# A change to a kernel

A Trainium2 kernel in raw Bass. Each change is traced through the code before it is run; then its result is given, and at the end why.

## The inputs

From the reference program:

~~~python
kernel_name = 'mk_early_fusion_d1_tok_img512_r4_4e34ba'
~~~

The reference program's inputs, by name, type and shape:

~~~text
x: float32 [8, 518, 518, 3]
txt: float32 [8, 77, 128]
L0_tok_conv_w: float32 [16, 16, 15, 128]
L0_tok_conv_b: float32 [128]
L0_tok_gamma: float32 [128]
L0_tok_beta: float32 [128]
L0_tok_dense_w: float32 [128, 128]
L0_tok_dense_b: float32 [128]
L0_attn_W_in: float32 [128, 1536]
L0_attn_b_in: float32 [1536]
L0_attn_W_out: float32 [512, 128]
L0_attn_b_out: float32 [128]
L0_ffn_pos_w: float32 [128, 1, 3]
L0_ffn_pos_b: float32 [128]
L0_ffn_qkv_w: float32 [384, 128]
L0_ffn_qkv_b: float32 [384]
L0_ffn_wo_w: float32 [128, 128]
L0_ffn_wo_b: float32 [128]
~~~

## The kernel

This version passes the check below. Parts that the changes do not touch are left out, as marked.

~~~python
from contextlib import ExitStack
import concourse.bass as bass
from concourse import mybir
B, IMG, CH = 8, 518, 3
P, D = 16, 128
G = (IMG - P) // P + 1
TXT = 77
L = G * G + TXT
NT = (L + 127) // 128
NPT = G * G // 128
LP = NT * 128
LAST = L - (NT - 1) * 128
U = P + 2
UV = U * CH
KU = 2 * UV
NK = U // 2
HA, DK = 8, 64
NP = HA // 2
HF, DF = 8, 16
TOK_EPS, EPS = 1e-3, 1e-5
NEG = -2.0 ** 127
FAR = -2.0 ** 100
MASK = -1.0e9
SHIFTS = [(1, 1), (1, 0), (1, 2), (0, 1), (2, 1)]
Q_PARTS = [0, 0, 1, 1, 0, 2, 1, 2]
K_PARTS = [0, 1, 0, 1, 2, 0, 2, 1]
class Heap:
    def __init__(self, items=()):
        self.items = sorted(items)
    def push(self, item):
        a, lo, hi = self.items, 0, len(self.items)
        while lo < hi:
            mid = (lo + hi) // 2
            if a[mid] < item:
                lo = mid + 1
            else:
                hi = mid
        a.insert(lo, item)
    def pop(self):
        return self.items.pop(0)
    def __bool__(self):
        return bool(self.items)
    def first(self):
        return self.items[0]
HALF = 512
MAIN = 2 * HALF
TAIL = L - MAIN
TILES = HF * NT
BATCH = 4
BATCHES = TILES // BATCH
SLOTS = BATCH + 1
X_SLOTS = 2
STACKS = 3
QUARTER = TILES // 4
PB_SLOTS = 4
PT_SLOTS = 4
BANKS = 3
WG = [list(range(g, min(g + 4, NT))) for g in range(0, NT, 4)]
def pieces(i):
    width = min(128 * (i + 1), L)
    return [(a, min(a + HALF, width)) for a in range(0, width, HALF)]
def groups(i):
    return [[(k, hh) for k in range(i + 1)[2 * g:2 * g + 2] for hh in range(2)] for g in range((i + 2) // 2)]
def last_turn(i, j):
    return min(2 * j + 1, len(groups(i)) - 1)
def x_slot(c, i):
    return 0 if i == 0 else 1 + (c * (NPT - 1) + i - 1) % X_SLOTS
UNIT = [(c, p, i) for c in range(B) for p in range(NP) for i in range(NT)]
FILL = [(*u, j) for u in UNIT for j in range(len(pieces(u[2])))]
WIDE = [f for f in FILL if f[3] < 2]
TURNED = [(*u, g) for u in UNIT for g in range(len(groups(u[2])))]
UNIT_NO, FILL_NO, WIDE_NO, TURNED_NO = ({e: n for n, e in enumerate(x)} for x in (UNIT, FILL, WIDE, TURNED))
OTHER = [(c, i) for c in range(B) for i in range(1, NPT)]
STEP = 6.3
IMAGE = TILES * STEP
class Plan:
    def __init__(self):
        self.events, self.later, self.bank_of, self.use_of = {}, {}, {}, {}
    def add(self, engine, us, due, event, *behind, opens=None, closes=None, lag=0.12, long=False):
        assert event not in self.events, event
        self.events[event] = [engine, us, due, list(behind), opens, closes, lag, long]
    def arrange(self):
        events = self.events
        left, follow = {}, {}
        for e, (_g, _u, _d, behind, *_r) in events.items():
            behind = set(behind)
            left[e] = len(behind)
            for b in behind:
                assert b in events, (e, b)
                follow.setdefault(b, []).append(e)
        order = {g: [] for g in ("PE", "ACT", "DVE", "POOL", "SP")}
        ready = {g: Heap() for g in order}
        busy = {g: 0.0 for g in order}
# ... lines 94 to 99 left out
        while done < len(events):
            while soon and soon.first()[0] <= now + 1e-9:
                _t, _n, e = soon.pop()
                ready[events[e][0]].push((events[e][2], _n, e))
# ... lines 104 to 147 left out
            if soon:
                times.append(soon.first()[0])
            while tick and tick.first() <= now + 1e-9:
                tick.pop()
            if tick:
                times.append(tick.first())
            times = [t for t in times if t > now + 1e-9]
            assert times or done == len(events)
# ... lines 156 to 158 left out
def make_plan():
    plan = Plan()
    add = plan.add
    def group(event, us, due, evac, evac_us, *behind, evac_engine="ACT", evac_behind=()):
        add("PE", us, due, event, *behind, *evac_behind, opens=event)
        add(evac_engine, evac_us, due + 1.0, evac, event, *evac_behind, closes=event)
    for c in range(B):
# ... lines 166 to 189 left out
        for i in range(NPT):
            add("POOL", 0.38, due + 1, ("normal_t", c, i), ("newton_t", c))
        for g in range(2):
            group(("turn_z", c, g), 0.6, due + 2, ("copy_z", c, g), 0.59, *[("normal_t", c, i) for i in WG[g]],
                  evac_behind=[("resid", c - 1)] + [("turn_2", c - 1, gg) for gg in range(3)] if c else [])
            group(("dense", c, g), 1.2, due + 3, ("copy_h", c, g), 0.59, ("copy_z", c, g),
                  evac_behind=[("add_res", c - 1, g)] if c else [])
            add("POOL", 1.25, due + 4, ("bias_h", c, g), ("copy_h", c, g))
        add("SP", 0.1, due, ("load_txt", c), *([("add_res", c - 1, 2)] if c else []), lag=3.0)
        for i in range(NT):
# ... lines 200 to 203 left out
        for i in range(NT):
            add("POOL", 0.38, due + 6, ("normal_1", c, i), ("newton_1", c), *[("dense", c, g) for g in range(2)],
                *([("turn_2", c - 1, i // 4)] if c else []))
        for g, ts in enumerate(WG):
            group(("turn_1", c, g), 0.16 * len(ts), due + 7, ("copy_1", c, g), 0.15 + 0.11 * len(ts),
                  *[("normal_1", c, i) for i in ts],
                  evac_behind=[("proj", c - 1, NP - 1, s, gg) for s in range(3) for gg in range(3)] if c else [])
        add("POOL", 2.5, due + 30, ("resid", c), *[("normal_1", c, i) for i in range(NT)])
        add("POOL", 2.5, due + 30, ("resid_b", c), ("resid", c))
        fills = [f for f in FILL if f[0] == c]
        pace = 56 * STEP / len(fills)
        def fill_due(n):
            return c0 + 1 * STEP + n * pace
        last_fill = [f for f in fills if f[1] == NP - 1][-1]
        for p in range(NP):
# ... lines 219 to 236 left out
            for n in mine:
# ... lines 238 to 262 left out
                if diagonal:
                    J = j
                    if J:
                        add("POOL", 0.2, due + 3, ("gap", c, p, i), ("rowmax", *f))
                        add("ACT", 0.23, due + 3, ("correct", c, p, i), ("gap", c, p, i), ("exp_part", *f),
                            *([("scale", *two_ago)] if two_ago else []))
                        add("POOL", 0.45 if J == 1 else 0.65, due + 4, ("total", c, p, i), ("correct", c, p, i))
                    add("DVE", 0.16, due + 4, ("invert", c, p, i), ("total", c, p, i) if J else ("exp_part", *f),
                        *([("scale", *two_ago)] if two_ago else []))
                    work = sum(2 * ((zz - aa) * 0.00085 + 0.3) for aa, zz in pieces(i))
                    add("POOL", work, due + 5, ("scale", c, p, i), ("invert", c, p, i))
                    for g, blocks in enumerate(groups(i)):
                        m = TURNED_NO[c, p, i, g]
                        t_due = due + 8 + 2.0 * g
                        group(("turn_causal", c, p, i, g), 0.15 * len(blocks), t_due, ("copy_causal", c, p, i, g),
                              0.17 + 0.105 * len(blocks), ("scale", c, p, i),
                              evac_behind=[("sum_causal", *TURNED[m - PT_SLOTS])] if m >= PT_SLOTS else [])
                        add("PE", 0.165 * len(blocks), t_due + 2, ("sum_causal", c, p, i, g),
# ... lines 281 to 296 left out
        add("DVE", 0.2, due + 10, ("var_2", c), *[("stat_2", c, i) for i in range(NT)])
        add("ACT", 0.45, due + 10, ("ln_2", c), ("var_2", c))
        add("DVE", 1.0, due + 10, ("newton_2", c), ("ln_2", c), *([("normal_2", c - 1, NT - 1)] if c else []))
        for i in range(NT):
            add("POOL", 0.38, due + 11, ("normal_2", c, i), ("newton_2", c), ("resid", c), ("turn_1", c, i // 4))
        for g, ts in enumerate(WG):
            group(("turn_2", c, g), 0.16 * len(ts), due + 12, ("copy_2", c, g), 0.15 + 0.11 * len(ts),
                  *[("normal_2", c, i) for i in ts],
                  evac_behind=[("outp", c - 2, gg) for gg in range(3)] * (c >= 2) +
                  [("fv", c - 1, gg) for gg in range(3)] * (c >= 1))
        add("POOL", 2.5, due + 60, ("wo_add", c), *[("normal_2", c, i) for i in range(NT)])
        add("ACT", 1.1, due + 13, ("pos0", c), *[("copy_2", c, g) for g in range(3)],
            )
        add("DVE", 1.4, due + 14, ("pos1", c), ("pos0", c))
        add("DVE", 1.4, due + 14, ("pos2", c), ("pos1", c))
        for s in range(2):
            for g in range(3):
                group(("fqk", c, s, g), 1.15 if g < 2 else 0.3, due + 16, ("keep_f", c, s, g), 1.3 if g < 2 else 0.7,
                      ("pos2", c), evac_behind=[("scores", *last_fill), ("res", c, NT - 1)])
            add("POOL", 2.5, due + 17, ("split1", c, s), *[("keep_f", c, s, g) for g in range(3)])
            add("POOL", 1.3, due + 17, ("split2", c, s), ("split1", c, s))
            add("POOL", 2.5, due + 17, ("split3", c, s), ("split2", c, s))
        add("SP", 0.2, due + 18, ("save", c), *[("split3", c, s) for s in range(2)],
            *([("stack", c - 2, 3)] if c >= 2 else []), lag=6.0)
        for q in range(4):
            gone = 4 * c + q - STACKS
            add("SP", 1.3, due + 20 + q * QUARTER * STEP, ("stack", c, q), ("save", c),
                *([("logits", gone // 4, QUARTER * (gone % 4 + 1) - 1)] if gone >= 0 else []), lag=12.0)
        for g, ts in enumerate(WG):
            group(("fv", c, g), 0.3 * len(ts), due + 22, ("keep_v", c, g), 0.15 + 0.11 * len(ts), ("pos2", c),
                  evac_behind=[("sum_sparse", c - 1, BATCHES - 1, 2)] if c else [])
        for t in range(TILES):
            n = c * TILES + t
            def tile(back):
                return ((n - back) // TILES, (n - back) % TILES)
            due = s0 + t * STEP
            first = due - 2 * STEP
            add("PE", 0.5, first, ("logits", c, t), ("stack", c, t // QUARTER),
                *([("exp_all", *tile(1))] if n else []))
            add("DVE", 1.31, first, ("first", c, t), ("logits", c, t))
            add("DVE", 1.38, first, ("strike", c, t), ("first", c, t),
                *([("turn_sparse", *tile(3), 2)] if n >= 3 else []))
            add("POOL", 0.2, first, ("negate", c, t), ("first", c, t))
            add("ACT", 1.2, first, ("exp_all", c, t), ("strike", c, t), ("negate", c, t),
                *([("add", *tile(2))] if n >= 2 else []))
            add("DVE", 1.31, first, ("second", c, t), ("strike", c, t))
            add("DVE", 1.38, first, ("cut", c, t), ("second", c, t))
            add("POOL", 1.13, first + 5, ("mark", c, t), ("cut", c, t))
            add("POOL", 2.4, first + 6, ("add", c, t), ("mark", c, t), ("exp_all", c, t))
            for j, ks in enumerate(WG):
                prior = []
                if n >= SLOTS:
                    oc, ot = tile(SLOTS)
                    prior = [("sum_sparse", oc, ot // BATCH, 2)]
                group(("turn_sparse", c, t, j), 0.15 * len(ks), due + 0.5 * j, ("copy_sparse", c, t, j),
                      0.17 + 0.105 * len(ks), ("add", c, t),
                      *([("turn_sparse", c, t, j - 1)] if j else []), evac_behind=prior)
            if t % BATCH == BATCH - 1:
                b = t // BATCH
                for third in range(3):
                    add("PE", 0.93, due + 3 + third, ("sum_sparse", c, b, third),
                        *([("sum_sparse", c, b, third - 1)] if third else
                          [("copy_sparse", c, t - g, j) for g in range(BATCH) for j in range(3)] +
                          [("keep_v", c, g) for g in range(3)] +
                          ([("back", c, b - 1)] if b else [("back", c - 1, BATCHES - 1)] if c else [])),
                        opens=("sums_s", c, b), closes=(third == 2), long=True)
                add("ACT", 0.27, due + 6, ("stow", c, b), ("sum_sparse", c, b, 2),
                    *([("back", c, b - 1)] if b else [("back", c - 1, BATCHES - 1)] if c else []),
                    closes=("sums_s", c, b))
                group(("back", c, b), 0.17, due + 8, ("keep_o", c, b), 0.22, ("stow", c, b),
                      evac_behind=[("mix", c - 1)] if c else [])
        due = s0 + IMAGE + 3 * STEP
        add("DVE", 0.6, due, ("rden", c), *[("keep_o", c, b) for b in range(BATCHES)])
        add("POOL", 2.6, due, ("mix", c), ("rden", c), *([("pos2", c + 1)] if c + 1 < B else []))
        for g, ts in enumerate(WG):
            group(("turn_o", c, g), 0.16 * len(ts), due + 1, ("copy_o", c, g), 0.15 + 0.11 * len(ts), ("mix", c),
                  *[(k, c + 1, *r) for k, r in [("fqk", (s, gg)) for s in range(2) for gg in range(3)] +
                    [("fv", (gg,)) for gg in range(3)] if c + 1 < B])
            group(("outp", c, g), 0.3 * len(ts), due + 2, ("add_out", c, g), 0.15 + 0.14 * len(ts), ("copy_o", c, g),
                  evac_engine="DVE", evac_behind=[("wo_add", c)])
        add("SP", 0.2, due + 3, ("store", c), *[("add_out", c, g) for g in range(3)], lag=8.0)
    return plan
PLAN = make_plan()
ORDER = PLAN.arrange()
NTH = {}
# ... lines 382 to 386 left out
def nth(*event):
    return NTH[event]
def image_tile(c, t, back):
    return (c * TILES + t - back) // TILES, (c * TILES + t - back) % TILES
def build(nc, x, txt, conv_w, conv_b, gamma, beta, dense_w, dense_b, W_in, b_in, W_out, b_out,
          pos_w, pos_b, qkv_w, qkv_b, wo_w, wo_b, out):
    f32, bf16 = mybir.dt.float32, mybir.dt.bfloat16
    ALU = mybir.AluOpType
    ACT = mybir.ActivationFunctionType
    AX = mybir.AxisListType
    ctx = ExitStack()
    with ctx:
        def sb(name, shape, dt=f32):
            return ctx.enter_context(nc.sbuf_tensor(name, shape, dt))
        def sem(name):
            return ctx.enter_context(nc.semaphore(name))
# ... lines 403 to 415 left out
        WT = sb("WT", [D, 4, D])
        X = sb("X", [128, 1 + X_SLOTS, U * UV])
        XT = sb("XT", [128, NK * 128])
        Wp = sb("Wp", [D, 2, 3, 2 * DK])
        HN = sb("HN", [128, NPT, D])
        H = sb("H", [128, NT, D])
# ... lines 422 to 424 left out
        PB = sb("PB", [128, PB_SLOTS, 2, HALF])
        PBt = sb("PBt", [128, 2, TAIL])
        PTc = sb("PTc", [128, PT_SLOTS, HALF])
        OT = sb("OT", [128, NP, LP])
# ... lines 429 to 432 left out
        A = sb("A", [128, 3, L])
        E1 = sb("E1", [128, 2, L])
        PT = sb("PT", [128, SLOTS, LP])
        VF_W = NT * HF * (DF + 1)
        Vf = sb("Vf", [128, VF_W + 32 - (DF + 1)])
        spread = sb("spread", [128, 128])
        Os = sb("Os", [128, TILES, DF + 1])
        rden = sb("rden", [128, TILES])
        st = sb("st", [128, 3, NT, 6])
        mv = sb("mv", [128, 3, NT, 2])
# ... lines 443 to 453 left out
        rinv = sb("rinv", [128, 2, 2])
        top = sb("top", [128, 3, 16])
        negtop = sb("negtop", [128, 3])
        stage = stack[:, :, :, :, :].rearrange("p n a h t -> p (n a h t)").bitcast(f32)
        fold = stage[:, 0:5 * NK * D].rearrange("p (s t d) -> p s t d", s=5, t=NK)
# ... lines 459 to 468 left out
        LN = {"t": 0, "1": 1, "2": 2}
        def Vf_of(rows, k, h):
            o = (k * HF + h) * (DF + 1)
            return Vf[0:rows, o:o + 32]
        def chunk(c, p, i, j):
            if j == 2:
                return PBt[:, :, :]
            a, z = pieces(i)[j]
            return PB[:, WIDE_NO[c, p, i, j] % PB_SLOTS, :, 0:z - a]
        def span(g):
            return slice(HALF * g, min(HALF * g + HALF, LP))
        logit_ps = ctx.enter_context(nc.psum_tensor("logit_ps", [128, 3 * HALF], f32))
        score_ps = ctx.enter_context(nc.psum_tensor("score_ps", [128, 2 * HALF], f32))
        bank_ps = [ctx.enter_context(nc.psum_tensor(f"bank_ps{b}", [128, HALF], f32)) for b in range(BANKS)]
        score_v = score_ps[:, :].rearrange("p (h n) -> p h n", h=2)
        scratch = nc.dram_tensor("qk_parts", (2, 2, 3, D, LP), bf16, kind="Internal").ap()
# ... lines 485 to 526 left out
        split_done = sem("split_done")
        top8 = sem("top8")
        cut8 = sem("cut8")
        top16 = sem("top16")
        cut16 = sem("cut16")
        negated = sem("negated")
        logit_free = sem("logit_free")
        marked = sem("marked")
# ... lines 535 to 537 left out
        def bank(group):
            return bank_ps[PLAN.bank_of[group]]
        def claim(group):
            b, use = PLAN.bank_of[group], PLAN.use_of[group]
            if use > 0:
                nc.tensor.wait_ge(bank_free[b], use)
            return bank_ps[b]
        def done(group):
            return bank_done[PLAN.bank_of[group]]
        def free(group):
            return bank_free[PLAN.bank_of[group]]
        def filled(eng, group):
            eng.wait_ge(bank_done[PLAN.bank_of[group]], PLAN.use_of[group] + 1)
            return bank_ps[PLAN.bank_of[group]]
        def copied(eng, *of):
            for b in range(BANKS):
                uses = [PLAN.use_of[group] + 1 for group in of if PLAN.bank_of[group] == b]
                if uses:
                    eng.wait_ge(bank_free[b], max(uses))
        conv_v = conv_w.rearrange("h w c d -> w c h d")
        FIRST_LOADS, ALL_LOADS = 16, 18
# ... lines 559 to 561 left out
        def _(sp):
            def load(dst, src):
                sp.dma_start(dst, src).then_inc(w_loaded, 16)
# ... lines 565 to 578 left out
            for s, (du, dv) in enumerate(SHIFTS):
                for par in range(2):
                    ph0 = (par - du) % 2
                    t0 = (ph0 + du) // 2
                    for c in range(CH):
                        first = par * UV + dv * CH + c
                        sp.dma_start(fold[first:first + CH * (P - 1) + 1:CH, s, t0:t0 + P // 2, :],
                                     conv_v[:, CH * s + c, ph0::2, :]).then_inc(fold_loaded, 16)
            sp.dma_start(Wf[KU:KU + 1, 0, :], conv_b.rearrange("(o n) -> o n", o=1)).then_inc(fold_loaded, 16)
            x_flat = x.rearrange("b h w c -> b (h w c)")
            win_v = W_in.rearrange("c (p h s d) -> p s c h d", p=NP, h=2, s=3)
            def patches(b, row, rows, j0, j1, e0):
                start = x_flat[b].offset + (row * IMG * CH + j0 * P * CH - CH + e0)
                return bass.AP(x.tensor, start, [[P * CH, j1 - j0], [IMG * CH, rows], [1, UV - e0]])
# ... lines 593 to 662 left out
        def _(pool):
            nc.gpsimd.memset(stage[:, 0:5 * NK * D], 0.0).then_inc(zeroed, 1)
            nc.gpsimd.memset(Wf[:, 0, :], 0.0).then_inc(zeroed, 1)
            pool.wait_ge(zeroed, 2)
            nc.gpsimd.memset(ident[:, :], 0.0).then_inc(cleared, 1)
            nc.gpsimd.memset(mask_b[:, :], 0.0).then_inc(cleared, 1)
# ... lines 669 to 672 left out
            nc.gpsimd.memset(XT[:, 0:128], 1.0).then_inc(cleared, 1)
            pool.wait_ge(cleared, 7)
            nc.gpsimd.affine_select(out=ident[:, :], in_=ident[:, :], compare_op=ALU.not_equal, fill=1.0,
                                    base=0, pattern=[[-1, 128]], channel_multiplier=1).then_inc(consts, 1)
            nc.gpsimd.affine_select(out=mask_b[:, :], in_=mask_b[:, :], compare_op=ALU.is_ge, fill=MASK,
                                    base=0, pattern=[[-1, 128]], channel_multiplier=1).then_inc(consts, 1)
            pool.wait_ge(consts, 2)
            nc.gpsimd.tensor_copy(ident_b[:, :], ident[:, :]).then_inc(consts, 1)
            pool.wait_ge(fold_loaded, 16 * 31)
            nc.gpsimd.tensor_tensor(Wf[0:KU], fold[0:KU, 0], fold[0:KU, 1], ALU.add).then_inc(setup_g, 1)
            for s in range(2, 5):
                pool.wait_ge(setup_g, s - 1)
                nc.gpsimd.tensor_tensor(Wf[0:KU], Wf[0:KU], fold[0:KU, s], ALU.add).then_inc(setup_g, 1)
            pool.wait_ge(setup_g, 4)
            pool.wait_ge(setup_done, 4)
            small = [0]
            def settle(ins):
                ins.then_inc(total_g, 1)
                small[0] += 1
                pool.wait_ge(total_g, small[0])
            def rows_of(tile_row):
                return tile_row.unsqueeze(1)
            for e in ORDER["POOL"]:
                event, c, *of = e
                if event in ("normal_t", "normal_1", "normal_2"):
                    i, = of
                    k = LN[event[-1]]
                    pool.wait_ge(rstd_known[k], nth("newton_" + event[-1], c))
                    if event == "normal_1" and i == 0:
                        for g in range(2):
                            filled(pool, ("dense", c, g))
                    src = HN[:, i, :] if k == 0 else H[:, i, :] if k == 1 else H1[:, c % 2, i, :]
                    dst = HN[:, i, :] if k == 0 else X1[:, i, :]
                    nc.gpsimd.tensor_scalar(dst, src, rstd[:, k, i:i + 1], shift[:, k, i:i + 1], ALU.mult, ALU.add
                                            ).then_inc(normal[k], 1)
                elif event == "bias_h":
                    g, = of
                    copied(pool, ("dense", c, g))
                    rows = H[:, 4 * g:4 * g + 4, :]
                    nc.gpsimd.tensor_tensor(rows, rows, dbB[:, :].unsqueeze(1).broadcast_to((128, 4, D)), ALU.add
                                            ).then_inc(biased, 1)
                elif event == "resid":
                    pool.wait_ge(normal[1], max(nth("normal_1", c, i) for i in range(NT)))
                    nc.gpsimd.tensor_tensor(H[:, :, :], H[:, :, :], X1[:, :, :], ALU.add).then_inc(resid_x, 1)
                elif event == "resid_b":
                    pool.wait_ge(resid_x, c + 1)
                    nc.gpsimd.tensor_tensor(H[:, :, :], H[:, :, :],
                                            boutB[:, :].unsqueeze(1).broadcast_to((128, NT, D)), ALU.add
                                            ).then_inc(resid_done, 1)
                elif event == "gap":
                    p, i = of
                    s, J = UNIT_NO[c, p, i] % 2, len(pieces(i)) - 1
                    pool.wait_ge(rowmax, nth("rowmax", c, p, i, J))
                    nc.gpsimd.tensor_tensor(gaps[:, s, 0:J, :],
                                            negmax[:, s, J, :].unsqueeze(1).broadcast_to((128, J, 2)),
                                            negmax[:, s, 0:J, :], ALU.subtract).then_inc(gap_known, 1)
                elif event == "total":
                    p, i = of
                    s, J = UNIT_NO[c, p, i] % 2, len(pieces(i)) - 1
                    pool.wait_ge(corrected, nth("correct", c, p, i))
                    settle(nc.gpsimd.tensor_tensor(sums[:, s, 0:J, :], fix[:, s, 0:J, :], rowsum[:, s, 0:J, :],
                                                   ALU.mult))
                    if J == 2:
                        settle(nc.gpsimd.tensor_tensor(sums[:, s, 0, :], sums[:, s, 0, :], sums[:, s, 1, :], ALU.add))
                    nc.gpsimd.tensor_tensor(sums[:, s, 0, :], sums[:, s, 0, :], rowsum[:, s, J, :], ALU.add
                                            ).then_inc(totalled, 1)
                elif event == "scale":
                    p, i = of
                    s, J = UNIT_NO[c, p, i] % 2, len(pieces(i)) - 1
                    pool.wait_ge(inverted, nth("invert", c, p, i))
                    for j in range(J + 1):
                        w = chunk(c, p, i, j)
                        for hh in range(2):
                            by = fix[:, s, j, hh:hh + 1] if j < J else 1.0
                            last = nc.gpsimd.tensor_scalar(w[:, hh, :], w[:, hh, :], rinv[:, s, hh:hh + 1], by,
                                                           ALU.mult, ALU.mult)
                    last.then_inc(scaled, 1)
                elif event == "wo_add":
                    pool.wait_ge(normal[2], max(nth("normal_2", c, i) for i in range(NT)))
                    rows = H1[:, c % 2, :, :]
                    nc.gpsimd.tensor_tensor(rows, rows, woB[:, :].unsqueeze(1).broadcast_to((128, NT, D)), ALU.add
                                            ).then_inc(wo_added, 1)
                elif event == "split1":
                    s, = of
                    copied(pool, *[("fqk", c, s, g) for g in range(3)])
                    nc.gpsimd.tensor_tensor(qkf[:, s, :], qkf[:, s, :], parts[:, s, 0, :], ALU.subtract
                                            ).then_inc(split_g, 1)
                elif event == "split2":
                    s, = of
                    pool.wait_ge(split_g, nth("split1", c, s) + nth("split2", c, s) - 1)
                    nc.gpsimd.tensor_copy(parts[:, s, 1, :], qkf[:, s, :]).then_inc(split_g, 1)
                elif event == "split3":
                    s, = of
                    pool.wait_ge(split_g, nth("split1", c, s) + nth("split2", c, s))
                    nc.gpsimd.tensor_tensor(parts[:, s, 2, :], qkf[:, s, :], parts[:, s, 1, :], ALU.subtract
                                            ).then_inc(split_done, 1)
                elif event == "negate":
                    n = c * TILES + of[0]
                    pool.wait_ge(top8, n + 1)
                    nc.gpsimd.tensor_scalar(negtop[:, n % 3:n % 3 + 1], top[:, n % 3, 0:1], -1.0, 0.0,
                                            ALU.mult, ALU.add).then_inc(negated, 1)
                elif event == "mark":
                    n = c * TILES + of[0]
                    pool.wait_ge(cut16, n + 1)
                    nc.gpsimd.tensor_scalar(A[:, n % 3, :], A[:, n % 3, :], FAR / -NEG, FAR, ALU.mult, ALU.add
                                            ).then_inc(marked, 1)
                elif event == "add":
                    n = c * TILES + of[0]
                    pool.wait_ge(logit_free, n + 1)
                    pool.wait_ge(marked, n + 1)
                    nc.gpsimd.tensor_tensor(A[:, n % 3, :], A[:, n % 3, :], E1[:, n % 2, :], ALU.add
                                            ).then_inc(chosen, 1)
                elif event == "mix":
                    pool.wait_ge(rden_known, c + 1)
                    if c + 1 < B:
                        pool.wait_ge(pos_done, c + 2)
                    nc.gpsimd.tensor_tensor(Oc.rearrange("p t (h d) -> p h t d", h=HF),
                                            Os[:, :, 0:DF].rearrange("p (h t) d -> p h t d", h=HF),
                                            rden[:, :].rearrange("p (h t) -> p h t", h=HF).unsqueeze(3).broadcast_to(
                                                (128, HF, NT, DF)), ALU.mult).then_inc(mixed, 1)
        @block.tensor
        def _(pe):
            def chunks(start, width):
                cuts = [start] + [x for x in range(HALF, 3 * HALF, HALF) if start < x < start + width] + [start + width]
                return list(zip(cuts, cuts[1:]))
            def turn(where, srcs):
                for j, src in enumerate(srcs):
                    w = src.shape[-1]
                    last = nc.tensor.transpose(where[0:w, 128 * j:128 * j + 128], src, ident[:, :])
                return last
            pe.wait_ge(consts, 3)
            pe.wait_ge(setup_v, 3)
            nc.tensor.matmul(score_ps[:, 0:D], columns[:, 0, :], dW, start=True, stop=True)
            for q in range(NP):
                last = nc.tensor.matmul(score_ps[:, HALF:HALF + D], columns[:, 1 + q, :], Wo1[:, q, :],
                                        start=(q == 0), stop=(q == NP - 1))
            last.then_inc(setup_pe, 1)
            pe.wait_ge(w_loaded, 16 * ALL_LOADS)
            for s in range(4):
# ... lines 812 to 819 left out
            for e in ORDER["PE"]:
# ... lines 821 to 894 left out
                elif event == "turn_causal":
                    p, i, g = of
                    where = claim(e)
                    pe.wait_ge(scaled, nth("scale", c, p, i))
                    turn(where, [chunk(c, p, i, k // 4)[:, hh, 128 * (k % 4):min(128 * k + 128, L) - HALF * (k // 4)]
                                 for k, hh in groups(i)[g]]).then_inc(done(e), 1)
# ... lines 901 to 915 left out
                    if g == len(groups(i)) - 1:
                        last.then_inc(done(group), 1)
                elif event == "res":
                    t, = of
                    group = ("res", c, t // 4)
                    where = claim(group) if t % 4 == 0 else bank(group)
                    if t % 4 == 0:
                        copied(pe, *[("sums_c", c, NP - 1, tt) for tt in WG[t // 4]])
                    q0 = 128 * (t % 4)
                    for q in range(NP):
                        last = nc.tensor.matmul(where[:, q0:q0 + 128], OT[:, q, 128 * t:128 * t + 128], Wo1[:, q, :],
                                                start=(q == 0), stop=(q == NP - 1))
                    if t in (3, 7, 8):
                        last.then_inc(done(group), 1)
                elif event == "fqk":
                    s, g = of
                    where = claim(e)
                    pe.wait_ge(pos_done, c + 1)
                    cs = span(g)
                    nc.tensor.matmul(where[:, 0:cs.stop - cs.start], WT[:, s, :], xpT[:, cs], start=True, stop=True
                                     ).then_inc(done(e), 1)
                elif event == "fv":
                    g, = of
                    where = claim(e)
                    pe.wait_ge(pos_done, c + 1)
                    for q, i in enumerate(WG[g]):
                        last = nc.tensor.matmul(where[:, 128 * q:128 * q + 128], xpT[:, 128 * i:128 * i + 128],
                                                WT[:, 2, :], start=True, stop=True)
                    last.then_inc(done(e), 1)
                elif event == "logits":
                    t, = of
                    n = c * TILES + t
                    h, i = divmod(t, NT)
                    quarter = 4 * c + t // QUARTER
                    if t % QUARTER == 0:
                        pe.wait_ge(stacked[quarter % STACKS], 256 * (quarter // STACKS + 1))
                    if n > 0:
                        pe.wait_ge(logit_free, n)
                    for c0, c1 in chunks(0, L):
                        last = nc.tensor.matmul(logit_ps[:, c0:c1], stack[:, quarter % STACKS, 0, h % 2, 128 * i:128 * i + 128],
                                                stack[:, quarter % STACKS, 1, h % 2, c0:c1], start=True, stop=True)
                    last.then_inc(logit_done, 1)
                elif event == "turn_sparse":
                    t, j = of
                    n = c * TILES + t
                    where = claim(e)
                    if j == 0:
                        pe.wait_ge(chosen, n + 1)
                    turn(where, [A[:, n % 3, 128 * k:min(128 * k + 128, L)] for k in WG[j]]).then_inc(done(e), 1)
                elif event == "sum_sparse":
                    b, third = of
                    group = ("sums_s", c, b)
                    where = claim(group) if third == 0 else bank(group)
                    if third == 0:
                        copied(pe, *[("turn_sparse", c, BATCH * b + g, j) for g in range(BATCH) for j in range(3)])
                        if b == 0:
                            copied(pe, *[("fv", c, g) for g in range(3)])
                    for k in range(3 * third, 3 * third + 3):
                        rows = LAST if k == NT - 1 else 128
                        for g in range(BATCH):
                            t = BATCH * b + g
                            last = nc.tensor.matmul(where[32 * g:32 * g + 32, 0:128], Vf_of(rows, k, t // NT),
                                                    PT[0:rows, (c * TILES + t) % SLOTS, 128 * k:128 * k + 128],
                                                    start=(k == 0), stop=(k == NT - 1))
                    if third == 2:
                        last.then_inc(done(group), 1)
                elif event == "back":
                    b, = of
                    where = claim(e)
                    copied(pe, ("sums_s", c, b))
                    turn(where, [spread[:, :]]).then_inc(done(e), 1)
                elif event == "turn_o":
                    g, = of
                    where = claim(e)
                    pe.wait_ge(mixed, c + 1)
                    turn(where, [Oc[:, t, :] for t in WG[g]]).then_inc(done(e), 1)
                elif event == "outp":
# ... lines 993 to 1000 left out
        def _(act):
            nc.scalar.preload_act_table_set("natural_log_exp_and_others")
            for e in ORDER["ACT"]:
# ... lines 1004 to 1015 left out
                elif event in ("ln_t", "ln_1", "ln_2"):
# ... lines 1017 to 1020 left out
                    act.wait_ge(logged[k], nth(event, c))
                    nc.scalar.activation(guess[:, k, 0:n], guess[:, k, 0:n], ACT.Exp, scale=-0.5
                                         ).then_inc(guessed[k], 1)
                elif event == "copy_z":
# ... lines 1025 to 1045 left out
                elif event == "keep_p":
# ... lines 1047 to 1052 left out
                    if s < 2:
                        nc.scalar.activation(qk[:, s, cs], where[:, 0:cs.stop - cs.start], ACT.Identity,
                                             bias=bqkv[:, p, s:s + 1], scale=DK ** -0.5 if s == 0 else 1.0
                                             ).then_inc(free(group), 1)
                    else:
                        nc.scalar.copy(qk[:, 2, cs], where[:, 0:cs.stop - cs.start]).then_inc(free(group), 1)
                elif event == "exp_part":
# ... lines 1060 to 1070 left out
                    for hh in range(2):
                        last = nc.scalar.activation(w[:, hh, :], score_v[:, hh, 0:w.shape[-1]], ACT.Exp,
                                                    bias=negmax[:, u % 2, j, hh:hh + 1], scale=1.0,
                                                    accum_out=rowsum[:, u % 2, j, hh:hh + 1])
                    last.then_inc(score_free, 1)
                elif event == "correct":
# ... lines 1077 to 1079 left out
                    if u >= 2:
                        act.wait_ge(scaled, nth("scale", *UNIT[u - 2]))
                    nc.scalar.activation(fix[:, u % 2, 0:J, :], gaps[:, u % 2, 0:J, :], ACT.Exp
                                         ).then_inc(corrected, 1)
                elif event == "copy_causal":
                    p, i, g = of
                    group = ("turn_causal", c, p, i, g)
                    where = filled(act, group)
                    w = 128 * len(groups(i)[g])
                    rows = LAST if groups(i)[g][0][0] == NT - 1 else 128
                    nc.scalar.copy(PTc[0:rows, TURNED_NO[(c, *of)] % PT_SLOTS, 0:w], where[0:rows, 0:w]
                                   ).then_inc(free(group), 1)
                elif event == "place":
                    p, i = of
                    group = ("sums_c", c, p, i)
                    where = filled(act, group)
                    nc.scalar.copy(OT[:, p, 128 * i:128 * i + 128], where[:, 0:128]).then_inc(free(group), 1)
                elif event == "pos0":
                    copied(act, *[("turn_2", c, g) for g in range(3)])
                    nc.scalar.activation(xpT[:, 0:L], x2T[:, 0:L], ACT.Identity, bias=cols[:, 5:6],
                                         scale=posw1[:, 0:1]).then_inc(pos_first, 1)
                elif event == "keep_f":
                    s, g = of
                    group = ("fqk", c, s, g)
                    where = filled(act, group)
                    cs = span(g)
                    scale = D ** -0.5 if s == 0 else 1.0
                    nc.scalar.activation(qkf[:, s, cs], where[:, 0:cs.stop - cs.start], ACT.Identity,
                                         bias=fqkv[:, s:s + 1], scale=scale)
                    nc.scalar.activation(parts[:, s, 0, cs], where[:, 0:cs.stop - cs.start], ACT.Identity,
                                         bias=fqkv[:, s:s + 1], scale=scale).then_inc(free(group), 1)
                elif event == "keep_v":
                    g, = of
                    group = ("fv", c, g)
                    where = filled(act, group)
                    n = len(WG[g])
                    nc.scalar.copy(Vf[:, 0:VF_W].rearrange("p (t h e) -> p t h e", t=NT, h=HF)[:, WG[g][0]:WG[g][0] + n, :, 0:DF],
                                   where[:, 0:128 * n].rearrange("p (t h d) -> p t h d", t=n, h=HF)
                                   ).then_inc(free(group), 1)
                elif event == "exp_all":
                    n = c * TILES + of[0]
                    if n >= 2:
                        act.wait_ge(chosen, n - 1)
                    act.wait_ge(negated, n + 1)
                    act.wait_ge(cut8, n + 1)
                    nc.scalar.activation(E1[:, n % 2, :], logit_ps[:, 0:L], ACT.Exp,
                                         bias=negtop[:, n % 3:n % 3 + 1], scale=1.0).then_inc(logit_free, 1)
                elif event == "copy_sparse":
                    t, j = of
                    group = ("turn_sparse", c, t, j)
                    where = filled(act, group)
                    rows = LAST if j == len(WG) - 1 else 128
                    w = 128 * len(WG[j])
                    nc.scalar.activation(PT[0:rows, (c * TILES + t) % SLOTS, HALF * j:HALF * j + w], where[0:rows, 0:w],
                                         ACT.Relu).then_inc(free(group), 1)
                elif event == "stow":
                    b, = of
                    group = ("sums_s", c, b)
                    where = filled(act, group)
                    nc.scalar.copy(spread[:, :], where[:, 0:128]).then_inc(free(group), 1)
                elif event == "keep_o":
                    b, = of
                    group = ("back", c, b)
                    where = filled(act, group)
                    if c > 0 and b == 0:
                        act.wait_ge(mixed, c)
                    nc.scalar.copy(Os[:, BATCH * b:BATCH * b + BATCH, :],
                                   where[:, 0:128].rearrange("p (g e) -> p g e", g=BATCH)[:, :, 0:DF + 1]
                                   ).then_inc(free(group), 1)
                elif event == "copy_o":
                    g, = of
                    group = ("turn_o", c, g)
                    where = filled(act, group)
                    cs = span(g)
                    nc.scalar.copy(OcT[:, cs], where[:, 0:cs.stop - cs.start]).then_inc(free(group), 1)
        @block.vector
        def _(dve):
            dve.wait_ge(w_loaded, 16 * FIRST_LOADS)
            nc.vector.tensor_copy(columns[:, 0, :], cols[:, 1:2].broadcast_to((D, 128))).then_inc(setup_v, 1)
            for q in range(NP):
                last = nc.vector.tensor_copy(columns[:, 1 + q, :], bqkv[:, q, 2:3].broadcast_to((128, 128)))
            last.then_inc(setup_v, 1)
            nc.vector.tensor_copy(columns[:, 5, :], fqkv[:, 2:3].broadcast_to((128, 128))).then_inc(setup_v, 1)
            nc.vector.tensor_scalar(gW[:, :], dW, cols[:, 0:1], None, ALU.mult).then_inc(setup_v, 1)
            nc.vector.tensor_scalar(bqkv[:, :, 0], bqkv[:, :, 0], DK ** -0.5, None, ALU.mult).then_inc(setup_v, 1)
            nc.vector.tensor_scalar(fqkv[:, 0:1], fqkv[:, 0:1], D ** -0.5, None, ALU.mult).then_inc(setup_v, 1)
            nc.vector.tensor_scalar(posw1[:, :], cols[:, 3:4], 1.0, None, ALU.add).then_inc(setup_v, 1)
            dve.wait_ge(setup_v, 7)
# ... lines 1168 to 1177 left out
            def settle(ins):
                ins.then_inc(ln_v, 1)
                small["ln"] += 1
                dve.wait_ge(ln_v, small["ln"])
            for e in ORDER["DVE"]:
# ... lines 1183 to 1207 left out
                elif event in ("newton_t", "newton_1", "newton_2"):
# ... lines 1209 to 1213 left out
                    y, v, w = guess[:, k, 0:n], vareps[:, k, 0:n], newton[:, k, 0:n]
                    settle(nc.vector.tensor_tensor(w, v, y, ALU.mult))
                    settle(nc.vector.tensor_tensor(w, w, y, ALU.mult))
                    settle(nc.vector.tensor_scalar(w, w, -0.5, 1.5, ALU.mult, ALU.add))
                    settle(nc.vector.tensor_tensor(rstd[:, k, 0:n], y, w, ALU.mult))
                    nc.vector.scalar_tensor_tensor(shift[:, k, 0:n], mv[:, k, 0:n, 0], -1.0, rstd[:, k, 0:n],
                                                   ALU.mult, ALU.mult).then_inc(rstd_known[k], 1)
                elif event == "rowmax":
                    p, i, j = of
# ... lines 1223 to 1225 left out
                    if j == 0:
                        nc.vector.reduce_max(negmax[:, s, 0, :], score_v[:, :, 0:z - a], AX.X, negate=True
                                             ).then_inc(rowmax, 1)
                    else:
                        nc.vector.reduce_max(newmax[:, :], score_v[:, :, 0:z - a], AX.X, negate=True
                                             ).then_inc(max_v, 1)
                        small["max"] += 1
# ... lines 1233 to 1236 left out
                elif event == "invert":
                    p, i = of
                    u, J = UNIT_NO[c, p, i], len(pieces(i)) - 1
                    if u >= 2:
                        dve.wait_ge(scaled, nth("scale", *UNIT[u - 2]))
                    if J == 0:
                        dve.wait_ge(score_free, FILL_NO[c, p, i, 0] + 1)
# ... lines 1244 to 1260 left out
                elif event == "pos1":
                    dve.wait_ge(pos_first, c + 1)
                    nc.vector.scalar_tensor_tensor(xpT[:, 1:L], x2T[:, 0:L - 1], cols[:, 2:3], xpT[:, 1:L],
                                                   ALU.mult, ALU.add).then_inc(pos_v, 1)
                elif event == "pos2":
                    dve.wait_ge(pos_v, c + 1)
                    nc.vector.scalar_tensor_tensor(xpT[:, 0:L - 1], x2T[:, 1:L], cols[:, 4:5], xpT[:, 0:L - 1],
                                                   ALU.mult, ALU.add).then_inc(pos_done, 1)
                elif event == "first":
                    n = c * TILES + of[0]
                    dve.wait_ge(logit_done, n + 1)
                    nc.vector.max(top[:, n % 3, 0:8], logit_ps[:, 0:L]).then_inc(top8, 1)
                elif event == "strike":
                    t, = of
                    n = c * TILES + t
                    if n >= 3:
                        filled(dve, ("turn_sparse", *image_tile(c, t, 3), 2))
                    dve.wait_ge(top8, n + 1)
                    nc.vector.match_replace(A[:, n % 3, :], top[:, n % 3, 0:8], logit_ps[:, 0:L], NEG
                                            ).then_inc(cut8, 1)
                elif event == "second":
                    n = c * TILES + of[0]
                    dve.wait_ge(cut8, n + 1)
                    nc.vector.max(top[:, n % 3, 8:16], A[:, n % 3, :]).then_inc(top16, 1)
                elif event == "cut":
                    n = c * TILES + of[0]
                    dve.wait_ge(top16, n + 1)
                    nc.vector.match_replace(A[:, n % 3, :], top[:, n % 3, 8:16], A[:, n % 3, :], NEG
                                            ).then_inc(cut16, 1)
                elif event == "rden":
# ... lines 1291 to 1302 left out
_INS = ["x", "txt", "L0_tok_conv_w", "L0_tok_conv_b", "L0_tok_gamma", "L0_tok_beta", "L0_tok_dense_w",
        "L0_tok_dense_b", "L0_attn_W_in", "L0_attn_b_in", "L0_attn_W_out", "L0_attn_b_out", "L0_ffn_pos_w",
        "L0_ffn_pos_b", "L0_ffn_qkv_w", "L0_ffn_qkv_b", "L0_ffn_wo_w", "L0_ffn_wo_b"]
def kernel(**inputs):
# ... lines 1307 to 1311 left out
    for name in _INS:
        a = np.ascontiguousarray(inputs[name])
        arrays[f"in_{name}"] = a
        args.append(nc.dram_tensor(f"in_{name}", a.shape, mybir.dt.from_np(a.dtype), kind="ExternalInput").ap())
    args.append(nc.dram_tensor("out_0", (B, L, D), mybir.dt.float32, kind="ExternalOutput").ap())
# ... lines 1317 to 1320 left out
~~~

## The check

Each version is built for the chip and then run in the instruction-level simulator with its race detector on. The run must end, and the outputs must be finite and agree with the reference within bounds. A version can fail by a data race, a semaphore race, a deadlock, NaN or inf, wrong values, a read of memory that it has not written, or a refusal by the build. The simulator fills memory that was never written with NaN and refuses most reads of bytes that still belong to an earlier tile.

## Change 1, to the kernel above

~~~diff
--- before.py
+++ after.py
@@ -332,12 +332,12 @@
             due = s0 + t * STEP
             first = due - 2 * STEP
             add("PE", 0.5, first, ("logits", c, t), ("stack", c, t // QUARTER),
-                *([("exp_all", *tile(1))] if n else []))
+                *([("exp_all", *tile(1)), ("strike", *tile(1))] if n else []))
             add("DVE", 1.31, first, ("first", c, t), ("logits", c, t))
             add("DVE", 1.38, first, ("strike", c, t), ("first", c, t),
                 *([("turn_sparse", *tile(3), 2)] if n >= 3 else []))
             add("POOL", 0.2, first, ("negate", c, t), ("first", c, t))
-            add("ACT", 1.2, first, ("exp_all", c, t), ("strike", c, t), ("negate", c, t),
+            add("ACT", 1.2, first, ("exp_all", c, t), ("negate", c, t),
                 *([("add", *tile(2))] if n >= 2 else []))
             add("DVE", 1.31, first, ("second", c, t), ("strike", c, t))
             add("DVE", 1.38, first, ("cut", c, t), ("second", c, t))
@@ -951,6 +951,7 @@
                         pe.wait_ge(stacked[quarter % STACKS], 256 * (quarter // STACKS + 1))
                     if n > 0:
                         pe.wait_ge(logit_free, n)
+                        pe.wait_ge(cut8, n)
                     for c0, c1 in chunks(0, L):
                         last = nc.tensor.matmul(logit_ps[:, c0:c1], stack[:, quarter % STACKS, 0, h % 2, 128 * i:128 * i + 128],
                                                 stack[:, quarter % STACKS, 1, h % 2, c0:c1], start=True, stop=True)
@@ -1121,7 +1122,6 @@
                     if n >= 2:
                         act.wait_ge(chosen, n - 1)
                     act.wait_ge(negated, n + 1)
-                    act.wait_ge(cut8, n + 1)
                     nc.scalar.activation(E1[:, n % 2, :], logit_ps[:, 0:L], ACT.Exp,
                                          bias=negtop[:, n % 3:n % 3 + 1], scale=1.0).then_inc(logit_free, 1)
                 elif event == "copy_sparse":
~~~

### Trace

1. The diff in order.
 - Plan, `("logits", c, t)`: adds `("strike", *tile(1))` as a predecessor.
 - Plan, `("exp_all", c, t)`: drops `("strike", c, t)`, keeping `negate` and `("add", *tile(2))`.
 - PE: `logits` gains `pe.wait_ge(cut8, n)` beside `logit_free` for n > 0.
 - ACT: `exp_all` loses `act.wait_ge(cut8, n + 1)`.
 - Touched: `logit_ps`, `A`, `E1`, `top`, `negtop`, semaphores `cut8` and `logit_free`. No shape, slot count or allocation changes.

2. Sizes. G = (518-16)//16 + 1 = 32, so L = 1024 + 77 = 1101 and NT = 9. TILES = 72, and n runs 0 to 575. `logit_ps` is [128, 1536] f32, 6 KiB per partition, or three banks. `score_ps` has two banks and `bank_ps` three, making eight in all. Columns 0:1101 occupy all of the first two logit banks and 77 columns of the third, in all four quadrants.

3. Can PE overwrite `logit_ps` while `strike` still reads it? Previously `logit_free` reaching n implied this, because exp_all n-1 had waited `cut8` ≥ n. Now PE waits for it directly. `strike` increments `cut8` once per tile, on its own `match_replace`, and strike n-1 is the n-th increment. At n=1 PE needs cut8 ≥ 1, at n=300 it needs 300, at n=575 it needs 575. Strike n needs `top8` ≥ n+1, which needs logits n, so `cut8` cannot run ahead. The WAR hazard against the matmul is closed by `pe.wait_ge(cut8, n)`.

4. Can the new wait deadlock? Logits n needs strike n-1. Strike n-1 needs first n-1 and, from tile 3 on, `filled(dve, ("turn_sparse", *image_tile(c, t, 3), 2))`, which for strike n-1 is tile n-4. That turn needs `chosen` for tile n-4, so the dependency points backward. The plan gets the same edge, so the engine order can respect it; `arrange` is partly left out and is not guessed at. No cycle appears in the printed edges.

5. Are `E1`, `top` and `negtop` still safe?
 - exp_all n writes `E1[:, n % 2]` after `act.wait_ge(chosen, n - 1)`, so add n-2 has finished reading.
 - `add` n waits both `logit_free` n+1 and `marked` n+1, and `mark` waits `cut16`, which follows `cut8`. Both operands are therefore complete.
 - `negtop[:, n % 3]` is rewritten by negate n+3, after first n+3, which follows logits n+3 and its `logit_free` ≥ n+3, so exp_all n is finished.
 - `top[:, n % 3, 0:8]` is rewritten by first n+3, after logits n+3 waited `cut8` ≥ n+3.

 These slots remain ordered.

6. What now orders exp_all n against strike n? `strike` waits `dve.wait_ge(top8, n + 1)` and reads `logit_ps[:, 0:L]` on VectorE. `exp_all` waits `chosen` ≥ n-1 and `negated` ≥ n+1, then reads the same `logit_ps[:, 0:L]` on ScalarE. `negate` waits only `top8` ≥ n+1. Thus first n releases both branches, and the join comes only later, at `add` and at logits n+1. Neither engine waits for the other.

7. Trip n=0: first 0 sets top8 = 1. Strike 0 may start, needing about 1.38 us by the plan. Negate 0 takes about 0.2 us, then negated = 1 and exp_all 0 may start; its `chosen` wait is absent for n < 2. A middle trip such as n=300 needs chosen ≥ 299, which is tile 298 and says nothing about strike 300. At n=575 the condition is chosen ≥ 574 and negated ≥ 576, again without strike 575. The two streams can cover the same banks together on every tile.

8. Is this harmless because both are reads? The Trainium skill's page "PSUM — Partial Sum Buffer" says no: ScalarE and VectorE accesses to one bank and quadrant at once raise a collision, read against read included, and readers mostly receive wrong data. Both instructions span all quadrants and the same three banks, so no disjointness helps. The deleted `cut8` wait in `exp_all` was the only printed line keeping the two reads apart. The earlier read, `first`, is separated through `top8` and `negated`.

9. Remaining place: `second` and `cut` read and write only `A`, so they do not meet exp_all in PSUM. Buffer reuse, semaphore counts and operand legality close. The fault found is the unordered ScalarE and VectorE access to the logit banks, possible from tile 0 and on every later tile. The forecast is a PSUM bank conflict reported as a data race; the remaining doubt is whether the detector counts two reads.

Verdict before the run: it fails with a data race (chance of passing: 23 in 100).

### Result

The version failed with a data race.

~~~text
PsumBankConflict: PSUM bank conflict (core 0): Activation READ(logit_ps) and the earlier DVE READ(logit_ps) both use PSUM bank 0, partitions 0-31, and nothing orders them: the earlier instruction is DVE instruction #271 and engine Activation is only synchronized with DVE instructions through #269.
Prior Instruction I-53263 : DVE MatchReplace wait:S[top8]>=1 out=[dt.float32@A_set:[[3303, 128], [1, 1101]]] in=[dt.float32@top_set:[[48, 128], [1, 8]], dt.float32@logit_ps_set:[[1536, 128], [1, 1101]]] imm_value=-1.7014118346046923e+38  update:S[cut8]++1
Current Instruction I-41356 : ACT Activation wait:S[negated]>=1 out=[dt.float32@E1_set:[[2202, 128], [1, 1101]]] in=[dt.float32@logit_ps_set:[[1536, 128], [1, 1101]], dt.float32@negtop_set:[[3, 128], [1, 1]], 1, 0] func=ActivationFunctionType.Exp  update:S[logit_free]++1
~~~

## Trying a fix

Steps 6 to 8 found it: tile 0's `MatchReplace` (#271, `top8` >= 1) and `Exp` (`negated` >= 1) share bank 0, while Activation is synchronized only through #269. Making `strike` wait for `logit_free` separates them and keeps `exp_all` released from `cut8`.

~~~diff
--- before.py
+++ after.py
@@ -335,5 +335,5 @@
                 *([("exp_all", *tile(1)), ("strike", *tile(1))] if n else []))
             add("DVE", 1.31, first, ("first", c, t), ("logits", c, t))
-            add("DVE", 1.38, first, ("strike", c, t), ("first", c, t),
+            add("DVE", 1.38, first, ("strike", c, t), ("first", c, t), ("exp_all", c, t),
                 *([("turn_sparse", *tile(3), 2)] if n >= 3 else []))
             add("POOL", 0.2, first, ("negate", c, t), ("first", c, t))
@@ -1277,4 +1277,5 @@
                         filled(dve, ("turn_sparse", *image_tile(c, t, 3), 2))
                     dve.wait_ge(top8, n + 1)
+                    dve.wait_ge(logit_free, n + 1)
                     nc.vector.match_replace(A[:, n % 3, :], top[:, n % 3, 0:8], logit_ps[:, 0:L], NEG
                                             ).then_inc(cut8, 1)
~~~

Strike n now starts after exp_all n has completed, and logits n+1 waits for `cut8` >= n+1, so the logit banks have one user at a time. The next `logit_free` increment follows logits n+1 and cannot race this wait. Exp_all n looks back only to add n-2, so no cycle appears, and the plan carries the same edge. The remaining risk is a different engine order meeting a dependency in a left-out line. Chance of passing: 88 in 100.

The patched version passed the check.

The pass confirms that the plan edge and the `logit_free` wait together build and run clean; neither was tested alone, and the patched version was not run on a chip. The patch cures the fault: the two reads need some order, and this one keeps `exp_all` free of `strike` on its own tile. It gives up an early strike, which now also waits, through `exp_all`, for add n-2. No other printed place needs mending.

## Why change 1 failed

The deciding rule is on the Trainium skill's PSUM page: ScalarE and VectorE reads of one bank and quadrant at the same time collide, and the readers mostly get wrong data. Before the change, the `cut8` wait in `exp_all` put its read after strike's. A chip would be harmed when the reads meet in one bank at the same time; the plan's times, 0.2 for negate against 1.38 for strike, make overlap likely.

The trace in hindsight. The forecast before the run was right. Steps 6 to 8 decided it. The recount agrees: L = 1101, NT = 9, tiles 0 to 575, three logit banks, chosen ≥ 299 at n=300 and ≥ 574 at n=575. One clause of step 9 needs correcting: `second` also writes `top[:, n % 3, 8:16]` and `cut` also reads it, so they do not touch only `A`. Since `top` is in SBUF, the conclusion that they do not meet exp_all in PSUM still holds.

The result settles step 9's doubt: the detector does count two reads of one bank. It also bears out step 7 at tile 0. Step 4 left `arrange` unseen and claimed nothing from it. The patched version keeps the PE wait examined there, and with strike after exp_all that `cut8` wait also covers the older `logit_free` wait. The passing run showed no second fault.

To carry over. When a wait between two engines is removed because both only read a PSUM tile, check whether their reads share a bank and quadrant, since ScalarE and VectorE reads must still be ordered there, in one direction or the other; a wait moved to the next writer does not order the readers.
